# A change to a kernel

A Trainium2 kernel in raw Bass. Each change is traced through the code before it is run; then its result is given, and at the end why.

## The kernel

This version passes the check below. Parts that the changes do not touch are left out, as marked.

~~~python
import concourse.bass as bass
from concourse import mybir
from contextlib import ExitStack
import math
def gnn_kernel(nc, x, src, dst, etype, ew, bases, w_comp, h_bias, W1, b1, out):
    f32, bf16, f16 = mybir.dt.float32, mybir.dt.bfloat16, mybir.dt.float16
    i32, u32, u16 = mybir.dt.int32, mybir.dt.uint32, mybir.dt.uint16
    ALU = mybir.AluOpType
    ACT = mybir.ActivationFunctionType
    AX = mybir.AxisListType
    P = 128
    N, D = x.shape
    E = src.shape[0]
    R, NB = w_comp.shape
    FT = D // P
    NT = -(-N // P)
    XROWS = [min(P, N - P * i) for i in range(NT)]
    EP, EC = 125, E // 125
# ... lines 19 to 22 left out
    HUP = 2.0 ** 11
    ZDOWN = 2.0 ** -27
    FAC = 4096.0
    TN = 64
    HA = NT // 2
    NTI = 2 * NT
    PORDER = [5, 4, 6, 9, 3, 7, 2, 8, 1, 0]
    PAIR = [(2 * p, NTI - 1 - 2 * p) for p in range(NT)]
    PAIR_OF = [t // 2 if t % 2 == 0 else (NTI - 1 - t) // 2 for t in range(NTI)]
    TORDER = [t for p in PORDER for t in sorted(PAIR[p])]
    TROWS = [min(TN, N - TN * t) for t in range(NTI)]
    ROWS = [TN + TROWS[b] for a, b in PAIR]
    assert all(TROWS[a] == TN for a, b in PAIR)
    COL = [0] * NT
# ... lines 37 to 43 left out
        lo, hi = (math.sqrt(min(TN * k, N) / N) for k in (i, i + 1))
        return hi - lo
    SLOTS = [-(-int(E * share(i) + 2.0 * math.sqrt(E * share(i) * (1 - share(i)))) // P) for i in TORDER]
    WIN = [min(TN, 3 + math.ceil(1.2 * P * 2 * math.sqrt(N * min(TN * (i + 1), N)) / E)) for i in TORDER]
    S0 = [sum(SLOTS[:r]) for r in range(NTI)]
    SL = sum(SLOTS)
    LAST = [S0[r] + SLOTS[r] - 1 for r in range(NTI)]
    TILE_AT = [r for r in range(NTI) for _ in range(SLOTS[r])]
    C0 = -(-SL // P)
    SLP = C0 * P
    REP = 14
# ... lines 55 to 57 left out
    BQ = 4
    BATCHES = [(s, min(BQ, S0[r] + SLOTS[r] - s), r) for r in range(NTI) for s in range(S0[r], S0[r] + SLOTS[r], BQ)]
    BATCH_AT = [n for n, (s, k, r) in enumerate(BATCHES) for _ in range(k)]
    SRING = 3
    WPACK, WBITS, WLOAD = 4, 6, 6
    assert TN <= 1 << WBITS
    VB = 8
    VN = SLP // VB
    NVAL = -(-SL // VB)
    VEARLY = 3
    FOUR = P // R
    SPG = VB // FOUR
# ... lines 70 to 75 stand in the diff
    EKEPT = [(QL - 1, q, t) for q in range(EARLY_I[QL - 1]) for t in range(2)]
    TAIL = [PORDER[QL - 1], PORDER[QL]] + PORDER[0:QL - 1]
    H0 = S0[NTI - 2]
# ... lines 79 to 83 left out
    xbase_d = nc.dram_tensor("x_base", [N, D], f32, kind="Internal").ap()
    x1_d = nc.dram_tensor("x_layer1", [N, D], f32, kind="Internal").ap()
    types_d = nc.dram_tensor("types_by_slot", [SLP, P], bf16, kind="Internal").ap()
    cext_d = nc.dram_tensor("counts_any_order", [2, P, NT * N], f16, kind="Internal").ap()
    ctx = ExitStack()
    with ctx:
        def sb(name, shape, dt):
            return ctx.enter_context(nc.sbuf_tensor(name, shape, dt))
        def sem(name):
            return ctx.enter_context(nc.semaphore(name))
# ... lines 94 to 103 left out
        C = room_c[:, :].bitcast(f16).rearrange("p (a d) -> p a d", a=NT)
# ... lines 105 to 108 left out
        x1_t = sb("x1_t", [P, 2, D], f32)
# ... lines 110 to 113 left out
        dloc = sb("dloc", [P, SLV], bf16)
        code = sb("code", [P, SLV], bf16)
        srcs = sb("srcs", [P, SLV], u32)
        wtT = sb("wtT", [P, SLV], f32)
        types = sb("types", [P, TRING, SPG * P], bf16)
        slots = sb("slots", [1, SLP // WPACK], i32)
# ... lines 120 to 126 left out
        wparts = sb("wparts", [P, 3, 4 * NB], bf16)
        rel = sb("rel", [P, 1], f32)
        ident = sb("ident", [P, P], f32)
        ident_b = ident[:, :].bitcast(bf16).rearrange("p (c k) -> p c k", k=2)[:, :, 1]
        ones = sb("ones", [P, P], f32)
# ... lines 132 to 136 left out
        part_f, zeros, eps_t, eps0_t = (column[:, k:k + 1] for k in range(4))
        stats = sb("stats", [P, 6], f32)
        mv = sb("mv", [P, NT, 2], f32)
        rstd = sb("rstd", [P, NT], f32)
        nmr = sb("nmr", [P, NT], f32)
# ... lines 142 to 146 left out
        SQ_EW, SQ_WC, SQ_W, SQ_B, SQ_BASE, NSQ = 0, 1, 2, 3, 4, 4 + NB
        sq = sb("sq", [P, NSQ], f32)
        sq_max = sb("sq_max", [P, 1], f32)
        sq_all = sb("sq_all", [P, NSQ], f32)
        sq_diag = sb("sq_diag", [P, NSQ], f32)
        SC_V, SC_W, SC_U, SC_BASE, NSC = range(5)
# ... lines 153 to 156 left out
        scale, unscale = scale_i[:, :].bitcast(f32), unscale_i[:, :].bitcast(f32)
        unscale_x = sb("unscale_x", [P, 1], f32)
        def carve(words, at=0):
            state = [at]
            def take(dt, n):
                a = state[0]
                state[0] += n if dt in (f32, i32, u32) else -(-n // 2)
                assert state[0] <= words.shape[1], (state[0], words.shape)
                return words[:, a:state[0]].bitcast(dt)
            return take
        take_z, take_u, take_c = carve(zt_words[0]), carve(u_t[:, :, :].rearrange("p t d -> p (t d)")), carve(room_c[:, :])
        x_in = take_u(f32, NT * D).rearrange("p (t d) -> p t d", d=D)
# ... lines 169 to 177 left out
        part_i = take_z(i32, 1)
        blk_i = take_z(i32, 1)
        ident_fac = take_z(bf16, 2 * P).rearrange("p (s c) -> p s c", s=2)
        blk, wc, wbm = take_z(f32, 1), take_z(f32, NB), take_z(f32, 4)
        wblk = take_z(f32, 4 * NB).rearrange("p (t b) -> p t b", b=NB)
        take_w = carve(w1t[:, :, :, :].rearrange("p s f o -> p (s f o)").bitcast(f32))
        padr = take_w(f32, C0 * P * 4).rearrange("p (c e k) -> p c e k", c=C0, k=4)
# ... lines 185 to 190 left out
        v3, base_p, win_p, off_f, w_f, bw_f, low_f = (take_w(f32, C0) for _ in range(7))
        offs = take_w(u32, C0)
        iota_f = take_w(f32, P)
        take_h = carve(x1_t[:, :, :].rearrange("p k d -> p (k d)"))
        e_src, e_dst, e_typ = (take_h(i32, EC)[0:EP, :] for _ in range(3))
        take_h2 = carve(h_t[:, :])
        e_wt = take_h2(f32, EC)[0:EP, :]
        typ16 = take_h2(bf16, C0 * P).rearrange("p (c e) -> p c e", c=C0)
        take_h3 = carve(hT_t[:, :, :, :].rearrange("p s f n -> p (s f n)").bitcast(f32))
        e_nxt = take_h3(i32, EC)[0:EP, :]
        viol_s = take_h3(f32, 1)[0:EP, :]
# ... lines 202 to 210 stand in the diff
        gap_max = take_g(f32, SL)[0:1, :]
        assert all(TROWS[i] == TN for i in TORDER[:-1])
        rec = rec_w[0:EP, :].rearrange("p (c k) -> p c k", k=4)
        NSAME = SL - REP
        row_f, same, pack_f = rec_w[0:1, 0:SLP], rec_w[0:1, SLP:3 * SLP], rec_w[0:1, 3 * SLP:3 * SLP + SLP // WPACK]
        hops = same[:, NSAME:NSAME + SL + 1]
# ... lines 217 to 225 stand in the diff
        def table_of(i):
            return table_z[0:XROWS[i], i, :, :] if i < TZ else table_c[0:XROWS[i], i - TZ, :, :]
# ... lines 228 to 256 stand in the diff
            STEPS[HIST_AT + 7 + 12 * k].append(("hist", k))
# ... lines 258 to 264 stand in the diff
            t_done, t_free, t_ready, t_last = [], 0.0, {}, 0.0
            extra = [0.0] * (SL + NV)
# ... lines 267 to 357 left out
        s_enxt = sem("s_enxt")
        s_edges = sem("s_edges")
        s_wc = sem("s_wc")
        s_brow = sem("s_brow")
        s_xin = [sem(f"s_xin{i}") for i in range(NT)]
# ... lines 363 to 370 left out
        s_xbase = sem("s_xbase")
# ... lines 372 to 374 left out
        s_padr = sem("s_padr")
        s_loc = sem("s_loc")
        s_slotmm = sem("s_slotmm")
        s_tr = sem("s_tr")
        s_have = sem("s_have")
        s_gap = sem("s_gap")
        s_okmm = sem("s_okmm")
        s_flag = sem("s_flag")
        s_srcs = sem("s_srcs")
# ... lines 384 to 392 stand in the diff
        s_stat0 = sem("s_stat0")
        s_sd0 = sem("s_sd0")
# ... lines 395 to 401 stand in the diff
        s_types = [sem(f"s_types{k}") for k in range(TRING)]
# ... lines 403 to 405 left out
        s_vsum = sem("s_vsum")
        s_valf = sem("s_valf")
        s_valhi = sem("s_valhi")
        s_val = sem("s_val")
# ... lines 410 to 422 left out
        s_sqb = sem("s_sqb")
# ... lines 424 to 478 left out
        def shared_free(eng, use):
            n = SHARED.index(use)
            kind, k = SHARED[n - 1] if n else ("first", 0)
            if kind == "look":
                eng.wait_ge(s_vsum, k + 1)
            elif kind == "turn":
                eng.wait_ge(s_hlo, k + 1)
            elif kind == "proj":
                eng.wait_ge(s_ub, k + 1)
            elif kind == "wt":
                eng.wait_ge(s_wlo, k + 1)
# ... lines 490 to 498 stand in the diff
            return u_t[:, q, :].bitcast(f16)[:, D * s:D * (s + 1)]
# ... lines 500 to 536 left out
        def _(sp):
            for lo, hi in ECUT:
                sp.dma_start(e_dst[lo:hi, :], dst.rearrange("(p c) -> p c", p=EP)[lo:hi, :]).then_inc(s_edst, 16)
            for lo, hi in ECUT:
                sp.dma_start(e_typ[lo:hi, :], etype.rearrange("(p c) -> p c", p=EP)[lo:hi, :]).then_inc(s_edges, 16)
            for i in range(NT):
# ... lines 543 to 560 stand in the diff
                for t in range(FOUR):
                    s = VB * v + SPG * t
# ... lines 563 to 589 stand in the diff
            any_order = sp.value_load(flag[0:1, 0:1], min_val=0, max_val=1)
            with sp.If(any_order > 0):
                sp.wait_ge(s_xbase, 16 * NT)
# ... lines 593 to 605 left out
            def load_x(q):
                for d, n, p in halves(PORDER[q]):
# ... lines 608 to 616 stand in the diff
                sp.wait_ge(s_x1, q + 1)
                for d, n, p in halves(PORDER[q]):
                    sp.dma_start(x1_d[d:d + n, :], x1_t[p:p + n, q % 2, :]).then_inc(s_x1_out[q % 2], 16)
# ... lines 620 to 647 left out
        def _(pool):
# ... lines 649 to 665 left out
            for r in range(NTI):
                last = g.memset(gap_max[:, LAST[r]:LAST[r] + 1], float(WIN[r] - TN if r + 1 < NTI else TN - TROWS[TORDER[r]]))
# ... lines 668 to 670 left out
            for c in range(C0):
# ... lines 672 to 678 stand in the diff
            pool.wait_ge(s_tab0, 16 * (NT + 3))
# ... lines 680 to 705 left out
        def _(act):
# ... lines 707 to 709 left out
            for lo, hi in ECUT:
                act.dma_start(e_wt[lo:hi, :], ew.rearrange("(p c) k -> p (c k)", p=EP)[lo:hi, :]).then_inc(s_edges, 16)
            act.wait_ge(s_fill, 1)
            for lo, hi in ((0, 112), (112, EP - 1)):
# ... lines 714 to 722 stand in the diff
            for k, t in ((0, e_src), (2, e_typ), (3, e_wt)):
                a.copy(rec[:, :, k], t).then_inc(s_rec, 1)
            act.wait_ge(s_rec, 5)
# ... lines 726 to 747 stand in the diff
                a.copy(val_parts[:, VB * v:VB * (v + 1), :, 1].rearrange("p (t j) b -> p j t b", j=SPG),
# ... lines 749 to 751 left out
            def squares_of(n):
                if n < NB:
                    act.wait_ge(s_bin[n], 16)
                    t, k = base_in[:, n + 2, :, :].rearrange("p f o -> p (f o)"), SQ_BASE + n
# ... lines 756 to 766 stand in the diff
# ... lines 767 to 782 left out
            def flush(r):
# ... lines 784 to 793 left out
                for k in range(2):
                    a.copy(C[:, HA * k:HA * (k + 1), at:at + n],
# ... lines 796 to 807 stand in the diff
                r = ROWS[PORDER[q]]
                act.wait_ge(s_stat1, q + 1)
                a.activation(rstd[0:r, q:q + 1], mv[0:r, q, 1:2], ACT.Sqrt, bias=eps_t[0:r, :]).then_inc(s_sd1, 1)
# ... lines 811 to 867 left out
        def _(dve):
            v = nc.vector
            chain = [0]
            def link(ins):
                ins.then_inc(s_link, 1)
                chain[0] += 1
                dve.wait_ge(s_link, chain[0])
# ... lines 875 to 907 left out
            def moments0(i):
                r = XROWS[i]
# ... lines 910 to 917 stand in the diff
            v.tensor_copy(d_v[:, 0:1], a_v[:, 0:1])
            link(v.tensor_tensor(d_v[:, 1:NTI], a_v[:, 1:NTI], a_v[:, 0:NTI - 1], ALU.subtract))
            link(v.tensor_tensor(prod, steps, d_v.unsqueeze(1).to_broadcast([P, C0, NTI]), ALU.mult))
            link(v.reduce_sum(off_f, prod, AX.X))
# ... lines 922 to 998 stand in the diff
                link(v.tensor_scalar(he, bd.bitcast(i32), 23, None, ALU.logical_shift_right))
                link(v.tensor_scalar(he, he, 3.0, None, ALU.add))
                link(v.tensor_scalar(he, he, 1, None, ALU.logical_shift_right))
                v.tensor_scalar(sc, he, -1.0, 127.0 + 79.0, ALU.mult, ALU.add)
                link(v.tensor_scalar(us, he, 127.0 - 79.0, None, ALU.add))
# ... lines 1004 to 1022 stand in the diff
                    there = types[:, 0, :]
                elif k < TAHEAD:
                    dve.wait_ge(s_types_a, 16 * FOUR)
                    there = types_a[:, k - 1, :]
                else:
                    dve.wait_ge(s_types[k % TRING], 16 * FOUR * (len(range(k % TRING, k + 1, TRING)) - len([
                        j for j in range(1, TAHEAD) if j % TRING == k % TRING])))
                    there = types[:, k % TRING, :]
                if k >= 2:
                    dve.wait_ge(s_look, k - 1)
                v.tensor_scalar(oh_t[:, k % 2, :, :].rearrange("p j e -> p (j e)"), there, rel[:, :], None,
                                ALU.is_equal).then_inc(s_oht, 1)
            def values_full(k):
                dve.wait_ge(s_look, k + 1)
                if k >= 2:
                    dve.wait_ge(s_val, k - 1)
                v.reduce_sum(val_f[:, k % 2, :, :].rearrange("p (j t) b -> p j (t b)", t=4),
                             PS[:, MB, 0:3 * VB * NB].rearrange("p (j s c) -> p j c s", s=3, c=4 * NB), AX.X).then_inc(s_vsum, 1)
                dve.wait_ge(s_vsum, k + 1)
                full = val_f[:, k % 2, :, :].rearrange("p (j t) b -> p j t b", j=SPG)
                v.tensor_tensor(full, full, wtT[:, VB * k:VB * (k + 1)].rearrange("p (t j) -> p j t", j=SPG).unsqueeze(3).to_broadcast(
                    [P, SPG, FOUR, NB]), ALU.mult).then_inc(s_valf, 1)
            def values_low(k):
                hi, lo = (val_parts[:, VB * k:VB * (k + 1), :, s].rearrange("p (t j) b -> p j t b", j=SPG) for s in (1, 0))
                dve.wait_ge(s_valhi, k + 1)
# ... lines 1048 to 1074 stand in the diff
                w = WIN[r]
                there = n % SRING
# ... lines 1077 to 1088 left out
                v.tensor_tensor(sel[:, there, 0:k, 0:NB * w].rearrange("p k (b d) -> p k b d", b=NB),
                                mask.unsqueeze(2).to_broadcast([P, k, NB, w]),
                                val[:, s:s + k, :].unsqueeze(3).to_broadcast([P, k, NB, w]), ALU.mult).then_inc(s_sel, 1)
# ... lines 1092 to 1097 stand in the diff
            dve.wait_ge(s_flag, 1)
# ... lines 1099 to 1170 left out
            def own(r):
# ... lines 1172 to 1181 left out
                    dve.wait_ge(s_deg, r)
# ... lines 1183 to 1199 stand in the diff
                                       base_hl[:, n, 0, :, :], ALU.mult, ALU.subtract).then_inc(s_blo, 1)
# ... lines 1201 to 1281 left out
            for s in range(VEND):
# ... lines 1283 to 1287 left out
                for kind, k in STEPS[s]:
# ... lines 1289 to 1292 left out
                    elif kind == "types":
                        one_hot_types(k)
# ... lines 1295 to 1304 stand in the diff
                        split_w(k)
                    elif kind == "x1":
# ... lines 1307 to 1350 left out
        def _(pe):
            mm, tr = nc.tensor.matmul, nc.tensor.transpose
            pe.wait_ge(s_ohlt, NTI)
            pe.wait_ge(s_ident, 1)
            for j in range(EC // 20):
                last = mm(PS[:, 0, 0:NTI * 20], ones_b[0:EP, :], oh_lt[:, :, 20 * j:20 * (j + 1)], start=(j == 0),
# ... lines 1357 to 1369 stand in the diff
            last.then_inc(s_slotmm, 1)
            for bank, field in ((1, 1), (2, 0), (3, 3)):
# ... lines 1372 to 1378 stand in the diff
            mm(PS[:, 0, 2:3], ones[0:1, :], bad, start=True, stop=True).then_inc(s_okmm, 1)
            def look(k):
                shared_free(pe, ("look", k))
                pe.wait_ge(s_oht, k + 1)
                for j in range(VB // 4):
                    last = mm(PS[:, MB, 12 * NB * j:12 * NB * (j + 1)], oh_t[:, k % 2, j, :],
# ... lines 1385 to 1540 left out
            for s in range(VEND):
# ... lines 1542 to 1544 left out
                for kind, k in STEPS[s]:
# ... lines 1546 to 1556 stand in the diff
                        turn(k)
                    elif kind == "proj":
# ... lines 1559 to 1604 left out
def kernel(**inputs):
# ... lines 1606 to 1611 left out
    for name in _INS:
        a = _np.ascontiguousarray(inputs[name])
        arrays[f"in_{name}_dram"] = a
        args.append(nc.dram_tensor(f"in_{name}_dram", a.shape, _mybir.dt.from_np(a.dtype), kind="ExternalInput").ap())
# ... lines 1616 to 1620 left out
~~~

## The check

Each version is built for the chip and then run in the instruction-level simulator with its race detector on. The run must end, and the outputs must be finite and agree with the reference within bounds. A version can fail by a data race, a semaphore race, a deadlock, NaN or inf, wrong values, a read of memory that it has not written, or a refusal by the build. The simulator fills memory that was never written with NaN and refuses most reads of bytes that still belong to an earlier tile.

## Change 1, to the kernel above

~~~diff
--- before.py
+++ after.py
@@ -70,6 +70,8 @@
     TRING = 3
     TAHEAD = 8
     SLV = NVAL * VB
+    CE, LNA = 24, 4
+    assert VB * VEARLY <= CE
     QL = NT - 1
     EARLY_I = [QL - 1 if e < 3 else QL for e in range(QL)]
     EITEMS = [(e, q, t) for e in range(QL - 1) for q in range(EARLY_I[e]) for t in range(2)]
@@ -202,9 +204,6 @@
         b_row = sel[:, :, :, :].rearrange("p r k c -> p (r k c)")[0:1, 0:D]
         squares = val[:, :, :].rearrange("p t b -> p (t b)")
         junk = squares[:, SLV * NB - FT * D // 2:].bitcast(bf16)
-        take_v = carve(squares[:, 0:SLV * NB - FT * D // 2], VEARLY * VB * NB)
-        side_f, tile_f = take_v(f32, SLV), take_v(f32, SLV)
-        tile_s = take_v(u32, SLV)
         take_g = carve(gath_flat.bitcast(f32))
         viol = take_g(f32, EC)[0:EP, :]
         rec_w = take_g(f32, EC * 4)
@@ -217,9 +216,12 @@
         bad = same[:, 2 * SLP - 1:]
         assert NSAME + SL + 1 < 2 * SLP
         take_g = carve(gath_flat.bitcast(f32), 5 * ROW // 2)
-        win_c, valid, dloc_f, code_f = (take_g(f32, SLV) for _ in range(4))
+        win_c, valid, dloc_f = (take_g(f32, SLV) for _ in range(3))
         have, ok3 = take_g(f32, 1), take_g(f32, 3)
         ok = take_g(f32, 1)
+        first_u, first_t, first_s = (take_g(u32 if k == 0 else f32, CE) for k in range(3))
+        take_x = carve(x1_t[:, :, :].rearrange("p k d -> p (k d)"))
+        rest_u, rest_t, rest_s = (take_x(u32 if k == 0 else f32, SLV - CE) for k in range(3))
         PS = ctx.enter_context(nc.psum_tensor("PS", [P, 8, D], f32))
         CB, PB, MB, PB2 = 4, 5, 6, 7
         PBANK = [(PB, PB2)[q % 2] for q in range(NT)]
@@ -228,29 +230,31 @@
         def zbank(f):
             return PS[:, f, :].rearrange("p (b n) -> p b n", n=TN)
         NV = 20
-        LOWS, BEARLY = NT, 5
         STEPS = [[] for _ in range(SL + NV)]
         PROD = [[] for _ in range(SL + NV)]
         EARLY = [[] for _ in range(SL + NV)]
         NM = 3 * NB * FT
-        SQ_SETUP, SC_AT, BS_AT, WT_AT = BEARLY, 15, 17, 42
-        SQ_AT = [0, 3, 8, 13]
+        SQ_SETUP, SC_AT, WT_AT = 4, [6, 36], 40
+        BS_AT = [8, 10, 12, 14, 17, 19, 21, 23]
+        SQ_AT = [0, 0, 0, 1, 34]
         for r in range(NTI):
             STEPS[LAST[r]].append(("flush", r))
             STEPS[LAST[r] + (3 if r + 1 < NTI else 1)].append(("own", r))
         for n in range(NB):
-            STEPS[BS_AT + 5 * n // 2].append(("bsplit", n))
+            STEPS[BS_AT[n]].append(("bsplit", n))
         for n in range(SQ_SETUP, NB):
             STEPS[SQ_AT[n - SQ_SETUP]].append(("sqb", n))
         STEPS[SQ_AT[NB - SQ_SETUP]].append(("sqw", 0))
-        STEPS[SC_AT].append(("largest", 0))
-        STEPS[SC_AT + 1].append(("scale", 0))
+        STEPS[2].append(("codes", 0))
+        for n, at in enumerate(SC_AT):
+            STEPS[at].append(("largest", n + 1))
+            STEPS[at + 1].append(("scale", n + 1))
         for f in range(FT):
             STEPS[WT_AT + f].append(("wt", f))
         for v in range(VEARLY, NVAL):
             STEPS[VB * v - 23].append(("types", v))
             STEPS[VB * v - 18].append(("look", v))
-        HIST_AT = 46
+        HIST_AT = 150
         STEPS[HIST_AT].append(("hprep", 0))
         for k in range(NHIST):
             STEPS[HIST_AT + 4 + 12 * k].append(("hones", k))
@@ -258,7 +262,7 @@
         DEG_AT = LAST[NTI - 3] + 4
         STEPS[DEG_AT].append(("deg", 0))
         def place_products():
-            GATHER, LAND, FREE, READY, RESERVE, FIRST = 5.8, 12.0, 14.0, 15.0, 14, 30
+            GATHER, LAND, FREE, READY, RESERVE, FIRST = 5.8, 12.0, 14.0, 15.0, 14, 26
             def edge_units(s):
                 return 12 * (NB * WIN[TILE_AT[s]] / D + 0.02) + 0.4
             t_pe = t_g = 0.0
@@ -384,9 +388,10 @@
         s_cols = sem("s_cols")
         s_sq0 = sem("s_sq0")
         s_zero_sq = sem("s_zero_sq")
-        s_sqt = [sem("s_sqt0"), sem("s_sqt1")]
-        s_sqd = [sem("s_sqd0"), sem("s_sqd1")]
-        s_sqall = [sem("s_sqall0"), sem("s_sqall1")]
+        s_sqt = sem("s_sqt")
+        s_sqd = sem("s_sqd")
+        s_sqall = sem("s_sqall")
+        s_copied = sem("s_copied")
         s_sqread = sem("s_sqread")
         s_scaled = sem("s_scaled")
         s_wparts = sem("s_wparts")
@@ -395,7 +400,7 @@
         s_nmr0 = sem("s_nmr0")
         s_h0 = sem("s_h0")
         s_h0hi = sem("s_h0hi")
-        s_h0lo = sem("s_h0lo")
+        s_typ16 = sem("s_typ16")
         s_h0lo_pool = sem("s_h0lo_pool")
         s_tab0 = sem("s_tab0")
         s_typd = sem("s_typd")
@@ -490,9 +495,9 @@
             elif kind == "hist":
                 eng.wait_ge(s_histd, k + 1)
             elif kind == "largest":
-                eng.wait_ge(s_sqd[1], 1)
+                eng.wait_ge(s_sqd, k + 1)
             else:
-                eng.wait_ge(s_sqread, 1 if kind == "first" else 2)
+                eng.wait_ge(s_sqread, k + 1)
         def u_full(q):
             return u_t[:, q + 1, :] if q + 1 < NT else h_t[:, :]
         def u_part(q, s):
@@ -543,18 +548,15 @@
                 sp.dma_start(x_in[0:XROWS[i], i, :], x[P * i:P * i + XROWS[i], :]).then_inc(s_xin[i], 16)
             def load_base(n):
                 sp.dma_start(base_in[:, n + 2, :, :], bases[n, :, :].rearrange("(f p) o -> p f o", p=P)).then_inc(s_bin[n], 16)
+            load_base(0)
+            load_base(1)
+            sp.wait_ge(s_padr, 16 * C0)
             sp.wait_ge(s_ident_fac, 4)
             for lo, hi, side in ((0, HA, 0), (HA, NT - 1, 1)):
                 sp.dma_start(tab0_d[P * lo:P * hi, 2 * D:ROW].rearrange("(t p) c -> p t c", p=P).bitcast(bf16),
                              ident_fac[:, side, :].unsqueeze(1).to_broadcast([P, hi - lo, P])).then_inc(s_tab0, 16)
             sp.dma_start(tab0_d[P * (NT - 1):N, 2 * D:ROW].bitcast(bf16), ident_fac[0:XROWS[NT - 1], 1, :]).then_inc(s_tab0, 16)
-            for i in range(NT):
-                sp.wait_ge(s_xin[i], 16)
-                sp.dma_start(xbase_d[P * i:P * i + XROWS[i], :], x_in[0:XROWS[i], i, :]).then_inc(s_xbase, 16)
-            load_base(0)
-            sp.wait_ge(s_padr, 16 * C0)
-            for n in range(1, BEARLY):
-                load_base(n)
+            load_base(2)
             def load_types(v):
                 if v:
                     sp.wait_ge(s_oht, v - TRING + 1 if v >= TAHEAD + TRING else 1)
@@ -563,27 +565,26 @@
                     sp.dma_start(types[R * t:R * (t + 1), v % TRING, :],
                                  types_d[s:s + SPG, :].rearrange("(p j) e -> p (j e)", p=1).to_broadcast([R, SPG * P])).then_inc(
                                      s_types[v % TRING], 16)
-            sp.wait_ge(s_loc, 2 * C0)
-            for c in range(C0):
-                sp.dma_start(types_d[P * c:P * (c + 1), :], typ16[:, c, :]).then_inc(s_typd, 16)
             for i in range(NT):
-                if i == 4:
-                    sp.wait_ge(s_typd, 16 * C0)
-                    load_types(0)
-                if i < LOWS:
-                    sp.wait_ge(s_h0lo_pool, i + 1)
-                else:
-                    sp.wait_ge(s_h0lo, i - LOWS + 1)
+                if i == 7:
+                    sp.wait_ge(s_typ16, C0)
+                    for c in range(C0):
+                        sp.dma_start(types_d[P * c:P * (c + 1), :], typ16[:, c, :]).then_inc(s_typd, 16)
+                sp.wait_ge(s_h0lo_pool, i + 1)
                 sp.dma_start(tab0_d[P * i:P * i + XROWS[i], 0:2 * D],
                              table_of(i).rearrange("p s d -> p (s d)")).then_inc(s_tab0, 16)
+            sp.wait_ge(s_typd, 16 * C0)
+            load_types(0)
             sp.wait_ge(s_tr, 3)
             for t in range(FOUR):
                 s = VB + SPG * t
                 sp.dma_start(types_a[R * t:R * (t + 1), :, :],
                              types_d[VB:VB * TAHEAD, :].rearrange("(v s) e -> v s e", s=VB)[:, SPG * t:SPG * (t + 1), :].rearrange(
                                  "v s e -> v (s e)").unsqueeze(0).to_broadcast([R, TAHEAD - 1, SPG * P])).then_inc(s_types_a, 16)
-            for n in range(BEARLY, NB):
+            for n in range(3, NB):
                 load_base(n)
+            for i in range(NT):
+                sp.dma_start(xbase_d[P * i:P * i + XROWS[i], :], x[P * i:P * i + XROWS[i], :]).then_inc(s_xbase, 16)
             sp.dma_start(hb_t[:, :], h_bias.rearrange("(p d) -> p d", p=1).to_broadcast([P, D])).then_inc(s_bias, 16)
             sp.dma_start(b1_t[:, :], b1.rearrange("(p d) -> p d", p=1).to_broadcast([P, D])).then_inc(s_bias, 16)
             sp.wait_ge(s_flag, 1)
@@ -608,9 +609,10 @@
                     sp.dma_start(x1_t[p:p + n, q % 2, :], xbase_d[d:d + n, :]).then_inc(s_xb[q % 2], 16)
             sp.wait_ge(s_tab0, 16 * (NT + 3))
             sp.dma_start(w_in, W1.rearrange("(c p) i -> p c i", p=P)).then_inc(s_win, 16)
-            sp.wait_ge(s_xbase, 16 * NT)
             for v in range(TAHEAD, TAHEAD + TRING):
                 load_types(v)
+            sp.wait_ge(s_xbase, 16 * NT)
+            sp.wait_ge(s_cols, 2)
             load_x(0)
             load_x(1)
             def keep_x1(q):
@@ -672,7 +674,7 @@
                 pool.indirect_dma_start(
                     out=padr[:, c, :, :].rearrange("p e k -> p (e k)"), out_offset=None, in_=rec_d[:, :],
                     in_offset=bass.IndirectOffsetOnAxis(ap=offs[:, c:c + 1], axis=0)).then_inc(s_padr, 16)
-            for i in range(LOWS):
+            for i in range(NT):
                 pool.wait_ge(s_h0hi, i + 1)
                 t = table_of(i)
                 g.tensor_tensor(t[:, 1, :], x_in[0:XROWS[i], i, :], t[:, 0, :], ALU.subtract).then_inc(s_h0lo_pool, 1)
@@ -714,9 +716,6 @@
                 act.dma_start(e_nxt[lo:hi, :],
                               dst[1 + EC * lo:1 + EC * hi].rearrange("(p c) -> p c", c=EC)).then_inc(s_enxt, 16)
             act.dma_start(e_nxt[EP - 1:EP, 0:EC - 1], dst[1 + (EP - 1) * EC:E].rearrange("(p c) -> p c", p=1)).then_inc(s_enxt, 16)
-            for t in range(4):
-                act.dma_start(wc[R * t:R * (t + 1), :], w_comp[:, :]).then_inc(s_wc, 16)
-            act.dma_start(b_row, b1.rearrange("(p d) -> p d", p=1)).then_inc(s_brow, 16)
             act.wait_ge(s_edst, 32)
             a.copy(rec[:, :, 1], e_dst).then_inc(s_rec, 1)
             act.wait_ge(s_edges, 96)
@@ -726,22 +725,36 @@
             for lo, hi in ECUT:
                 act.dma_start(rec_d[0:E, :].rearrange("(p c) k -> p (c k)", p=EP)[lo:hi, :], rec_w[lo:hi, :]).then_inc(s_rec_out, 16)
             act.dma_start(rec_d[E:E + P, :], past).then_inc(s_rec_out, 16)
-            act.wait_ge(s_zero_sq, 1)
-            act.wait_ge(s_brow, 16)
-            a.activation(squares[0:1, 0:D], b_row, ACT.Square, accum_out=sq[0:1, SQ_B:SQ_B + 1]).then_inc(s_sq0, 1)
-            act.wait_ge(s_stat0, 1)
-            a.activation(rstd[:, :], mv[:, :, 1], ACT.Sqrt, bias=eps0_t[:, :], scale=HUP ** -2).then_inc(s_sd0, 1)
-            act.wait_ge(s_nmr0, 1)
-            act.wait_ge(s_xbase, 16 * NT)
+            for t in range(4):
+                act.dma_start(wc[R * t:R * (t + 1), :], w_comp[:, :]).then_inc(s_wc, 16)
+            act.dma_start(b_row, b1.rearrange("(p d) -> p d", p=1)).then_inc(s_brow, 16)
+            def spread0(n, lo, hi):
+                act.wait_ge(s_stat0, n)
+                a.activation(rstd[:, lo:hi], mv[:, lo:hi, 1], ACT.Sqrt, bias=eps0_t[:, :], scale=HUP ** -2).then_inc(s_sd0, 1)
             def high(i):
                 act.wait_ge(s_h0, i + 1)
                 a.copy(table_of(i)[:, 0, :], x_in[0:XROWS[i], i, :]).then_inc(s_h0hi, 1)
-            for i in range(NT):
+            def normal0(i):
                 r = XROWS[i]
                 a.activation(x_in[0:r, i, :], x_in[0:r, i, :], ACT.Relu, bias=nmr[0:r, i:i + 1],
                              scale=rstd[0:r, i:i + 1]).then_inc(s_h0, 1)
                 if i:
                     high(i - 1)
+            spread0(1, 0, LNA)
+            act.wait_ge(s_nmr0, 1)
+            for i in range(LNA):
+                normal0(i)
+            act.wait_ge(s_zero_sq, 1)
+            act.wait_ge(s_brow, 16)
+            a.activation(squares[0:1, 0:D], b_row, ACT.Square, accum_out=sq[0:1, SQ_B:SQ_B + 1]).then_inc(s_sq0, 1)
+            spread0(2, LNA, NT)
+            act.wait_ge(s_nmr0, 2)
+            for i in range(LNA, NT):
+                normal0(i)
+                if i == 7:
+                    act.wait_ge(s_padr, 16 * C0)
+                    for c in range(C0):
+                        a.copy(typ16[:, c, :], padr[:, c, :, 2]).then_inc(s_typ16, 1)
             high(NT - 1)
             def val_hi(v):
                 act.wait_ge(s_valf, v + 1)
@@ -756,11 +769,23 @@
                 else:
                     act.wait_ge(s_win, 16)
                     t, k = w_in.rearrange("p c i -> p (c i)"), SQ_W
+                if n == NB:
+                    act.wait_ge(s_sqt, 2)
                 if n:
                     act.wait_ge(s_sqb, n)
                 a.activation(junk, t, ACT.Square, accum_out=sq[:, k:k + 1]).then_inc(s_sqb, 1)
-            act.wait_ge(s_sqt[0], 1)
-            for n in range(SQ_SETUP):
+            act.wait_ge(s_sqt, 1)
+            squares_of(0)
+            act.wait_ge(s_slotmm, 1)
+            a.copy(row_f, PS[0:1, PB, 0:SLP]).then_inc(s_copied, 1)
+            act.wait_ge(s_tr, 1)
+            a.copy(dloc_f, PS[:, 1, 0:SLV]).then_inc(s_copied, 1)
+            act.wait_ge(s_tr, 2)
+            a.copy(srcs[:, :], PS[:, 2, 0:SLV]).then_inc(s_srcs, 1)
+            act.wait_ge(s_tr, 3)
+            act.wait_ge(s_scaled, 1)
+            a.activation(wtT[:, :], PS[:, 3, 0:SLV], ACT.Copy, scale=scale[:, SC_V:SC_V + 1]).then_inc(s_copied, 1)
+            for n in range(1, SQ_SETUP):
                 squares_of(n)
             for v in range(VEARLY):
                 val_hi(v)
@@ -796,12 +821,14 @@
                            c_i[:, k, :].rearrange("p (a d) -> p a d", d=TN)[:, :, 0:n]).then_inc(s_cst, 1)
             def split_base(n):
                 if n == 0:
-                    act.wait_ge(s_scaled, 1)
+                    act.wait_ge(s_scaled, 2)
                 if n >= 2:
                     act.wait_ge(s_blo, n - 1)
                 a.activation(base_hl[:, n, 0, :, :], base_in[:, n + 2, :, :], ACT.Copy,
                              scale=scale[:, SC_BASE:SC_BASE + 1]).then_inc(s_bhi, 1)
             def split_w(f):
+                if f == 0:
+                    act.wait_ge(s_scaled, 3)
                 act.wait_ge(s_wtr, f + 1)
                 a.activation(w1t[:, 0, f, :], PS[:, MB, :], ACT.Copy, scale=scale[:, SC_W:SC_W + 1]).then_inc(s_whi, 1)
             def normalise(q):
@@ -910,8 +937,9 @@
                 dve.wait_ge(s_xin[i], 16)
                 link(v.bn_stats(stats[0:r, :], x_in[0:r, i, :]))
                 link(v.bn_aggr(mv[0:r, i, :], stats[0:r, :]))
-            moments0(0)
-            moments0(1)
+            for i in range(LNA):
+                moments0(i)
+            v.memset(stats[:, :], 0.0).then_inc(s_stat0, 1)
             dve.wait_ge(s_cntmm, 1)
             link(v.reduce_sum(cnt_v, PS[:, 0, 0:NTI * 20].rearrange("p (r c) -> p r c", c=20), AX.X))
             link(v.scalar_tensor_tensor(a_v, start_v, -float(P), cnt_v, ALU.mult, ALU.add))
@@ -922,77 +950,28 @@
             link(v.scalar_tensor_tensor(off_f, v3, float(P), off_f, ALU.mult, ALU.add))
             link(v.tensor_scalar(off_f, off_f, float(E), 0.0, ALU.min, ALU.max))
             v.tensor_copy(offs, off_f).then_inc(s_offs, 1)
-            for i in range(2, NT):
+            def spread0(n, lo, hi):
+                dve.wait_ge(s_sd0, n)
+                link(v.reciprocal(rstd[:, lo:hi], rstd[:, lo:hi]))
+                v.scalar_tensor_tensor(nmr[:, lo:hi], mv[:, lo:hi, 0], -1.0, rstd[:, lo:hi], ALU.mult, ALU.mult).then_inc(s_nmr0, 1)
+            spread0(1, 0, LNA)
+            for i in range(LNA, NT):
                 moments0(i)
             v.memset(stats[:, :], 0.0).then_inc(s_stat0, 1)
             dve.wait_ge(s_edges, 96)
+            dve.wait_ge(s_zero_sq, 1)
             v.tensor_reduce(sq[0:EP, SQ_EW:SQ_EW + 1], e_wt, AX.X, ALU.max, apply_absolute_value=True)
             dve.wait_ge(s_wc, 64)
             v.tensor_reduce(sq[:, SQ_WC:SQ_WC + 1], wc, AX.X, ALU.max, apply_absolute_value=True).then_inc(s_sq0, 1)
-            dve.wait_ge(s_sd0, 1)
-            link(v.reciprocal(rstd[:, :], rstd[:, :]))
-            v.scalar_tensor_tensor(nmr[:, :], mv[:, :, 0], -1.0, rstd[:, :], ALU.mult, ALU.mult).then_inc(s_nmr0, 1)
-            link(v.tensor_scalar(blk_i, part_i, R.bit_length() - 1, None, ALU.logical_shift_right))
-            link(v.tensor_copy(blk, blk_i))
-            dve.wait_ge(s_padr, 16 * C0)
-            v.tensor_copy(low_f, padr[:, :, 0, 1])
-            link(v.tensor_tensor(w_f, padr[:, :, 0, 1], base_p, ALU.subtract))
-            link(v.tensor_scalar(bw_f, win_p, -1.0, float(TN), ALU.mult, ALU.add))
-            link(v.tensor_tensor(w_f, w_f, bw_f, ALU.min))
-            link(v.tensor_scalar(w_f, w_f, 0.0, None, ALU.max))
-            link(v.tensor_tensor(bw_f, base_p, w_f, ALU.add))
-            for c in range(C0):
-                v.tensor_scalar(padr[:, c, :, 1], padr[:, c, :, 1], bw_f[:, c:c + 1], None, ALU.subtract).then_inc(s_loc, 1)
-            for c in range(C0):
-                v.tensor_copy(typ16[:, c, :], padr[:, c, :, 2]).then_inc(s_loc, 1)
-            def low(i):
-                dve.wait_ge(s_h0hi, i + 1)
-                t = table_of(i)
-                v.tensor_tensor(t[:, 1, :], x_in[0:XROWS[i], i, :], t[:, 0, :], ALU.subtract).then_inc(s_h0lo, 1)
+            spread0(2, LNA, NT)
             def columns_max(n):
-                dve.wait_ge(s_sqt[n], 1)
+                dve.wait_ge(s_sqt, n + 1)
                 link(v.tensor_reduce(sq_max[0:NSQ, :], PS[0:NSQ, MB, 0:P], AX.X, ALU.max))
-                v.tensor_scalar(sq_diag[0:NSQ, :], ident[0:NSQ, 0:NSQ], sq_max[0:NSQ, :], None, ALU.mult).then_inc(s_sqd[n], 1)
+                v.tensor_scalar(sq_diag[0:NSQ, :], ident[0:NSQ, 0:NSQ], sq_max[0:NSQ, :], None, ALU.mult).then_inc(s_sqd, 1)
             def columns_read(n):
-                dve.wait_ge(s_sqall[n], 1)
+                dve.wait_ge(s_sqall, n + 1)
                 v.tensor_copy(sq_all[:, :], PS[:, MB, 0:NSQ]).then_inc(s_sqread, 1)
                 dve.wait_ge(s_sqread, n + 1)
-            columns_max(0)
-            dve.wait_ge(s_enxt, 48)
-            link(v.tensor_tensor(viol, e_dst, e_nxt, ALU.is_gt))
-            v.reduce_sum(viol_s, viol, AX.X)
-            link(v.scalar_tensor_tensor(rel[:, :], blk, -float(R), part_f[:, :], ALU.mult, ALU.add))
-            link(v.tensor_scalar(wbm, iota_f[:, 0:4], blk, None, ALU.is_equal))
-            link(v.tensor_tensor(wblk, wc.unsqueeze(1).to_broadcast([P, 4, NB]),
-                                 wbm.unsqueeze(2).to_broadcast([P, 4, NB]), ALU.mult))
-            for s in range(3):
-                part = wparts[:, s, :].rearrange("p (t b) -> p t b", b=NB)
-                if s < 2:
-                    link(v.tensor_copy(part, wblk))
-                    link(v.tensor_tensor(wblk, wblk, part, ALU.subtract))
-                else:
-                    v.tensor_copy(part, wblk).then_inc(s_wparts, 1)
-            dve.wait_ge(s_slotmm, 1)
-            begins = PS[0:1, CB, 0:SLP].rearrange("p (g k) -> p g k", k=WPACK)
-            link(v.tensor_copy(pack_f, begins[:, :, WPACK - 1]))
-            for k in reversed(range(WPACK - 1)):
-                there = pack_f if k else slots[0:1, :]
-                link(v.scalar_tensor_tensor(there, pack_f, float(1 << WBITS), begins[:, :, k], ALU.mult, ALU.add))
-            link(v.tensor_copy(row_f, PS[0:1, PB, 0:SLP]))
-            v.tensor_tensor(same[:, 0:NSAME], row_f[:, REP:SL], row_f[:, 0:NSAME], ALU.is_equal)
-            dve.wait_ge(s_tr, 1)
-            link(v.tensor_copy(dloc_f, PS[:, 1, 0:SLV]))
-            link(v.tensor_tensor(valid, dloc_f, win_c, ALU.is_lt))
-            link(v.reduce_sum(have, valid[:, 0:SL], AX.X))
-            v.tensor_scalar(have, have, -float(E) / P, None, ALU.add).then_inc(s_have, 1)
-            dve.wait_ge(s_tr, 2)
-            v.tensor_copy(srcs[:, :], PS[:, 2, 0:SLV]).then_inc(s_srcs, 1)
-            begin = PS[0:1, CB, 0:SL + 1]
-            dve.wait_ge(s_gap, 1)
-            v.tensor_copy(hops[:, SL:SL + 1], begin[:, 0:1])
-            link(v.tensor_tensor(hops[:, 0:SL], begin[:, 1:SL + 1], gap_max, ALU.subtract))
-            link(v.tensor_tensor(hops[:, 0:SL], hops[:, 0:SL], begin[:, 0:SL], ALU.is_gt))
-            v.reduce_sum(bad, same[:, 0:NSAME + SL + 1], AX.X).then_inc(s_have, 1)
             def powers(lo, hi):
                 bd, he, sc, us = (t[:, lo:hi] for t in (bound, half_e, scale_i, unscale_i))
                 link(v.tensor_scalar(bd, bd, 1e-36, 1e36, ALU.max, ALU.min))
@@ -1004,19 +983,80 @@
                 v.tensor_scalar(sc, sc, 23, None, ALU.logical_shift_left)
                 link(v.tensor_scalar(us, us, 23, None, ALU.logical_shift_left))
             HH = 1.001 * D
+            link(v.tensor_scalar(blk_i, part_i, R.bit_length() - 1, None, ALU.logical_shift_right))
+            link(v.tensor_copy(blk, blk_i))
+            link(v.scalar_tensor_tensor(rel[:, :], blk, -float(R), part_f[:, :], ALU.mult, ALU.add))
+            link(v.tensor_scalar(wbm, iota_f[:, 0:4], blk, None, ALU.is_equal))
+            link(v.tensor_tensor(wblk, wc.unsqueeze(1).to_broadcast([P, 4, NB]),
+                                 wbm.unsqueeze(2).to_broadcast([P, 4, NB]), ALU.mult))
+            columns_max(0)
+            for s in range(3):
+                part = wparts[:, s, :].rearrange("p (t b) -> p t b", b=NB)
+                if s < 2:
+                    link(v.tensor_copy(part, wblk))
+                    link(v.tensor_tensor(wblk, wblk, part, ALU.subtract))
+                else:
+                    v.tensor_copy(part, wblk).then_inc(s_wparts, 1)
+            dve.wait_ge(s_padr, 16 * C0)
+            v.tensor_copy(low_f, padr[:, :, 0, 1])
+            link(v.tensor_tensor(w_f, padr[:, :, 0, 1], base_p, ALU.subtract))
+            link(v.tensor_scalar(bw_f, win_p, -1.0, float(TN), ALU.mult, ALU.add))
+            link(v.tensor_tensor(w_f, w_f, bw_f, ALU.min))
+            link(v.tensor_scalar(w_f, w_f, 0.0, None, ALU.max))
+            link(v.tensor_tensor(bw_f, base_p, w_f, ALU.add))
+            for c in range(C0):
+                v.tensor_scalar(padr[:, c, :, 1], padr[:, c, :, 1], bw_f[:, c:c + 1], None, ALU.subtract).then_inc(s_loc, 1)
             columns_read(0)
             link(v.tensor_scalar(sq_max[:, :], sq_all[:, SQ_EW:SQ_EW + 1], sq_all[:, SQ_WC:SQ_WC + 1], None, ALU.mult))
-            dve.wait_ge(s_tr, 3)
-            v.tensor_copy(wtT[:, :], PS[:, 3, 0:SLV])
             link(v.tensor_tensor(bound[:, SC_V:SC_V + 1], sq_max[:, :], sq_max[:, :], ALU.mult))
+            powers(SC_V, SC_V + 1)
+            v.memset(sq_max[:, :], 0.0).then_inc(s_scaled, 1)
+            dve.wait_ge(s_slotmm, 1)
+            begins = PS[0:1, CB, 0:SLP].rearrange("p (g k) -> p g k", k=WPACK)
+            link(v.tensor_copy(pack_f, begins[:, :, WPACK - 1]))
+            for k in reversed(range(WPACK - 1)):
+                there = pack_f if k else slots[0:1, :]
+                link(v.scalar_tensor_tensor(there, pack_f, float(1 << WBITS), begins[:, :, k], ALU.mult, ALU.add))
+            dve.wait_ge(s_copied, 1)
+            v.tensor_tensor(same[:, 0:NSAME], row_f[:, REP:SL], row_f[:, 0:NSAME], ALU.is_equal)
+            begin = PS[0:1, CB, 0:SL + 1]
+            dve.wait_ge(s_gap, 1)
+            v.tensor_copy(hops[:, SL:SL + 1], begin[:, 0:1])
+            link(v.tensor_tensor(hops[:, 0:SL], begin[:, 1:SL + 1], gap_max, ALU.subtract))
+            link(v.tensor_tensor(hops[:, 0:SL], hops[:, 0:SL], begin[:, 0:SL], ALU.is_gt))
+            v.reduce_sum(bad, same[:, 0:NSAME + SL + 1], AX.X).then_inc(s_have, 1)
+            dve.wait_ge(s_enxt, 48)
+            link(v.tensor_tensor(viol, e_dst, e_nxt, ALU.is_gt))
+            v.reduce_sum(viol_s, viol, AX.X)
+            dve.wait_ge(s_copied, 2)
+            link(v.tensor_tensor(valid, dloc_f, win_c, ALU.is_lt))
+            link(v.reduce_sum(have, valid[:, 0:SL], AX.X))
+            v.tensor_scalar(have, have, -float(E) / P, None, ALU.add).then_inc(s_have, 1)
+            def code_tiles(lo, hi, u, t, s):
+                link(v.tensor_scalar(u, srcs[:, lo:hi], P.bit_length() - 1, None, ALU.logical_shift_right))
+                link(v.tensor_copy(t, u))
+                link(v.tensor_scalar(u, srcs[:, lo:hi], TN.bit_length() - 1, 1, ALU.logical_shift_right, ALU.bitwise_and))
+                link(v.tensor_copy(s, u))
+                link(v.tensor_scalar(s, s, -2.0, 1.0, ALU.mult, ALU.add))
+                h = u.bitcast(f32)
+                link(v.tensor_scalar(h, t, HA - 0.5, -float(HA), ALU.is_gt, ALU.mult))
+                link(v.scalar_tensor_tensor(t, t, -float(HA // 2), h, ALU.add, ALU.add))
+                link(v.tensor_tensor(t, t, s, ALU.mult))
+            def code_columns(lo, hi, t):
+                for r in range(NTI):
+                    a, b = max(lo, S0[r]), min(hi, S0[r] + SLOTS[r] if r + 1 < NTI else SLV)
+                    if a < b:
+                        last = v.tensor_scalar(t[:, a - lo:b - lo], t[:, a - lo:b - lo], float(HA // 2), float(WIN[r]),
+                                               ALU.add, ALU.mult)
+                link(last)
+                link(v.scalar_tensor_tensor(t, dloc[:, lo:hi], 0.0, t, ALU.is_gt, ALU.mult))
+                v.tensor_tensor(code[:, lo:hi], t, dloc[:, lo:hi], ALU.add).then_inc(s_cols, 1)
+            dve.wait_ge(s_srcs, 1)
+            code_tiles(0, CE, first_u, first_t, first_s)
             dve.wait_ge(s_okmm, 1)
             link(v.tensor_scalar(ok3, PS[:, 0, 0:3], 0.0, None, ALU.is_equal))
             link(v.tensor_reduce(ok, ok3, AX.X, ALU.min))
             v.tensor_scalar(flag[0:1, :], ok[0:1, :], -1.0, 1.0, ALU.mult, ALU.add).then_inc(s_flag, 1)
-            for i in range(LOWS, NT):
-                low(i)
-            powers(SC_V, SC_V + 1)
-            link(v.tensor_scalar(wtT[:, :], wtT[:, :], scale[:, SC_V:SC_V + 1], None, ALU.mult))
             def one_hot_types(k):
                 if k == 0:
                     dve.wait_ge(s_types[0], 16 * FOUR)
@@ -1048,27 +1088,15 @@
                 v.tensor_tensor(lo, val_f[:, k % 2, :, :].rearrange("p (j t) b -> p j t b", j=SPG), hi,
                                 ALU.subtract).then_inc(s_val, 1)
             one_hot_types(0)
-            link(v.tensor_scalar(tile_s, srcs[:, :], P.bit_length() - 1, None, ALU.logical_shift_right))
-            link(v.tensor_copy(tile_f, tile_s))
+            one_hot_types(1)
+            link(v.tensor_scalar(valid, valid, ok, None, ALU.mult))
+            dve.wait_ge(s_copied, 3)
             values_full(0)
-            link(v.tensor_scalar(tile_s, srcs[:, :], TN.bit_length() - 1, 1, ALU.logical_shift_right, ALU.bitwise_and))
-            one_hot_types(1)
-            link(v.tensor_copy(side_f, tile_s))
-            link(v.tensor_scalar(code_f, tile_f, HA - 0.5, -float(HA), ALU.is_gt, ALU.mult))
+            link(v.scalar_tensor_tensor(dloc[:, :], dloc_f, 1.0, valid, ALU.add, ALU.mult))
+            code_columns(0, CE, first_t)
+            values_low(0)
             values_full(1)
-            link(v.scalar_tensor_tensor(tile_f, tile_f, -float(HA // 2), code_f, ALU.add, ALU.add))
             one_hot_types(2)
-            link(v.tensor_scalar(side_f, side_f, -2.0, 1.0, ALU.mult, ALU.add))
-            link(v.tensor_tensor(tile_f, tile_f, side_f, ALU.mult))
-            values_low(0)
-            values_full(2)
-            values_low(1)
-            link(v.scalar_tensor_tensor(tile_f, tile_f, float(HA // 2), win_c, ALU.add, ALU.mult))
-            link(v.tensor_tensor(code_f, tile_f, dloc_f, ALU.add))
-            link(v.tensor_scalar(valid, valid, ok, None, ALU.mult))
-            v.scalar_tensor_tensor(dloc[:, :], dloc_f, 1.0, valid, ALU.add, ALU.mult)
-            v.scalar_tensor_tensor(code[:, :], code_f, 1.0, valid, ALU.add, ALU.mult).then_inc(s_cols, 1)
-            values_low(2)
             dve.wait_ge(s_cols, 1)
             def select(n):
                 s, k, r = BATCHES[n]
@@ -1092,6 +1120,10 @@
             sent = 0
             while sent < SRING:
                 s, k, r = BATCHES[sent]
+                if (s + k - 1) // VB == 1 and s // VB == 1 and (sent == 0 or (BATCHES[sent - 1][0] + BATCHES[sent - 1][1] - 1) // VB == 0):
+                    values_low(1)
+                    values_full(2)
+                    values_low(2)
                 dve.wait_ge(s_val, (s + k - 1) // VB + 1)
                 select(sent)
                 sent += 1
@@ -1183,17 +1215,21 @@
                 v.reduce_sum(deg_p[:, :], C[:, :, col:col + n], AX.X).then_inc(s_degp, 1)
                 dve.wait_ge(s_degp, r + 1)
                 v.tensor_tensor(deg[:, :], deg[:, :], deg_p[:, :], ALU.add).then_inc(s_deg, 1)
-            def scales():
+            def scales_base():
                 columns_read(1)
                 link(v.tensor_reduce(bound[:, SC_BASE:SC_BASE + 1], sq_all[:, SQ_BASE:SQ_BASE + NB], AX.X, ALU.max))
+                powers(SC_BASE, SC_BASE + 1)
+                v.tensor_scalar(unscale_x[:, :], unscale[:, SC_V:SC_V + 1], unscale[:, SC_BASE:SC_BASE + 1],
+                                1.0 / (HUP * ZDOWN), ALU.mult, ALU.mult).then_inc(s_scaled, 1)
+                dve.wait_ge(s_scaled, 2)
+            def scales_w():
+                columns_read(2)
                 v.tensor_copy(bound[:, SC_W:SC_W + 1], sq_all[:, SQ_W:SQ_W + 1])
                 link(v.scalar_tensor_tensor(bound[:, SC_U:SC_U + 1], sq_all[:, SQ_W:SQ_W + 1], HH, sq_all[:, SQ_B:SQ_B + 1],
                                             ALU.mult, ALU.add))
                 link(v.tensor_scalar(bound[:, SC_U:SC_U + 1], bound[:, SC_U:SC_U + 1], 2.0, None, ALU.mult))
-                powers(SC_W, NSC)
-                v.tensor_scalar(unscale_x[:, :], unscale[:, SC_V:SC_V + 1], unscale[:, SC_BASE:SC_BASE + 1],
-                                1.0 / (HUP * ZDOWN), ALU.mult, ALU.mult).then_inc(s_scaled, 1)
-                dve.wait_ge(s_scaled, 1)
+                powers(SC_W, SC_U + 1)
+                v.memset(sq_max[:, :], 0.0).then_inc(s_scaled, 1)
             def split_base(n):
                 dve.wait_ge(s_bhi, n + 1)
                 v.scalar_tensor_tensor(base_hl[:, n, 1, :, :], base_in[:, n + 2, :, :], scale[:, SC_BASE:SC_BASE + 1],
@@ -1295,10 +1331,17 @@
                     elif kind == "look":
                         values_full(k)
                         values_low(k)
+                    elif kind == "codes":
+                        code_tiles(CE, SLV, rest_u, rest_t, rest_s)
+                        code_columns(CE, SLV, rest_t)
+                        dve.wait_ge(s_cols, 2)
                     elif kind == "largest":
-                        columns_max(1)
+                        columns_max(k)
                     elif kind == "scale":
-                        scales()
+                        if k == 1:
+                            scales_base()
+                        else:
+                            scales_w()
                     elif kind == "bsplit":
                         split_base(k)
                     elif kind == "wt":
@@ -1357,13 +1400,14 @@
                           stop=(j == EC // 20 - 1))
             last.then_inc(s_cntmm, 1)
             def columns_of(n):
-                tr(PS[0:NSQ, MB, 0:P], sq[:, :], ident[:, :]).then_inc(s_sqt[n], 1)
+                tr(PS[0:NSQ, MB, 0:P], sq[:, :], ident[:, :]).then_inc(s_sqt, 1)
             def largest(n):
-                pe.wait_ge(s_sqd[n], 1)
-                mm(PS[:, MB, 0:NSQ], ones[0:NSQ, :], sq_diag[0:NSQ, :], start=True, stop=True).then_inc(s_sqall[n], 1)
+                pe.wait_ge(s_sqd, n + 1)
+                mm(PS[:, MB, 0:NSQ], ones[0:NSQ, :], sq_diag[0:NSQ, :], start=True, stop=True).then_inc(s_sqall, 1)
             pe.wait_ge(s_sq0, 2)
             columns_of(0)
-            pe.wait_ge(s_loc, 2 * C0)
+            largest(0)
+            pe.wait_ge(s_loc, C0)
             for c in range(C0):
                 mm(PS[0:1, CB, P * c:P * (c + 1)], w_f[:, c:c + 1], ident[:, :], start=True, stop=True)
                 last = mm(PS[0:1, PB, P * c:P * (c + 1)], low_f[:, c:c + 1], ident[:, :], start=True, stop=True)
@@ -1372,7 +1416,6 @@
                 for c in range(C0):
                     last = tr(PS[:, bank, P * c:P * (c + 1)], padr[:, c, :, field], ident[:, :])
                 last.then_inc(s_tr, 1)
-            largest(0)
             pe.wait_ge(s_have, 2)
             mm(PS[:, 0, 0:1], ones[:, :], have, start=True, stop=True)
             mm(PS[:, 0, 1:2], ones[0:EP, :], viol_s, start=True, stop=True)
@@ -1546,11 +1589,11 @@
                     if kind == "look":
                         look(k)
                     elif kind == "largest":
-                        shared_free(pe, ("largest", 0))
-                        pe.wait_ge(s_sqb, NB + 1)
-                        columns_of(1)
+                        shared_free(pe, ("largest", k))
+                        pe.wait_ge(s_sqb, NB if k == 1 else NB + 1)
+                        columns_of(k)
                     elif kind == "scale":
-                        largest(1)
+                        largest(k)
                     elif kind == "wt":
                         turn_w(k)
                     elif kind == "turn":
~~~

### Trace

**1. Hunks, in order.**
- `CE, LNA = 24, 4` added.
- `take_v` scratch in `val` removed.
- `code_f` dropped; `first_*` (24 words each) carved in `gath_flat`, `rest_*` in `x1_t`.
- Schedule: `SC_AT = [6, 36]`, `BS_AT`, `SQ_AT`, `codes` at step 2, `WT_AT` 40, `HIST_AT` 150.
- `FIRST` 30 to 26.
- `s_sqt`, `s_sqd`, `s_sqall` become counters; `s_copied`, `s_typ16` added; `s_h0lo` removed.
- `shared_free` waits `s_sqd`, `s_sqread` at `k + 1`.
- SP: bases 0 and 1 first; `types_d` stores wait `s_typ16`; `xbase_d` copied from `x`; `s_cols >= 2` before `load_x`.
- Pool computes all low halves.
- ACT: `wc`, `b_row` loads later; layer norm in two groups; writes `typ16`; reads banks PB, 1, 2, 3; new `s_scaled` waits.
- DVE: setup reordered; `code_tiles`, `code_columns`; early values inside the `sent` loop; `scales_base`, `scales_w`.
- PE: `largest(0)` earlier; `s_loc >= C0`; `largest` and `scale` take `k`.

**2. Does the split layer norm close a cycle?** DVE runs moments 0 to 3 (`s_stat0` 1). ACT runs the Sqrt on columns 0:4 (`s_sd0` 1), and DVE writes `nmr` (`s_nmr0` 1). Tiles 4 to 9 repeat this with value 2. ACT's in-place Relu on `x_in[i]` follows `s_nmr0`, hence the `bn_stats` read of that tile. ACT's `s_padr` wait at `i == 7` needs `offs`, which DVE writes before its first `spread0`, and the `rec_d` stores, which ACT issued earlier. No cycle forms.

**3. The removed `act.wait_ge(s_xbase, ...)`.** It kept the Relu behind the DMA that read `x_in`. The copy now reads `x` in DRAM, so that reader is gone. `load_x(0)` still follows `sp.wait_ge(s_xbase, 16 * NT)`.

**4. `typ16` and `padr`.** ACT reads `padr[:, c, :, 2]` after `s_padr`. DVE writes only field 1, which is other bytes. SP waits `s_typ16 >= C0` before the stores and `s_typd >= 16 * C0` before `load_types(0)`. `s_loc` now gets `C0` increments, and PE waits for `C0`. The counts agree.

**5. Setup use of MB (bank 6).** PE waits `s_sq0 >= 2`, transposes (`s_sqt` 1), and DVE's `columns_max(0)` gives `s_sqd` 1. `largest(0)` gives `s_sqall` 1, and `columns_read(0)` gives `s_sqread` 1. `look(0)` has predecessor `("first", 0)` and waits `s_sqread >= 1`. Each access is chained to the one before.

**6. ACT's reads of banks 5, 1, 2, 3.** They wait `s_slotmm` and `s_tr` 1, 2, 3, while PE is writing a later bank. DVE meanwhile reads CB (bank 4) and bank 0. Could PE overwrite these banks early? DVE waits `s_copied` 1 and 2, `s_srcs`, and `s_copied` 3 before `values_full(0)`, hence before any `s_sel` increment. PE's slot matmuls are left out. `wtT` waits `s_scaled >= 1`, which is incremented after the last `link` of `powers`.

**7. Do the early values get issued?** If the first tile has more than 8 slots, the batches start at s = 0, 4, 8. `E` and `N` are not printed, so this is assumed. At `sent = 2`, `s // VB == 1` and the previous batch ends at slot 7, so `values_low(1)`, `values_full(2)` and `values_low(2)` are issued before the wait `s_val >= 2`. `val_hi(1)` sits behind `squares_of(3)`, whose base SP loads after `s_tr >= 3`. That wait depends on nothing later in DVE's stream.

**8. `rest_*` in `x1_t`.** It takes `3 * (SLV - 24)` of 1024 words, and `carve` asserts the fit. It overlaps `e_src`, `e_dst`, `e_typ`. DVE's read of `e_dst` is linked earlier, and ACT's copies precede `s_padr`. `load_x` overwrites it only after `s_cols >= 2`. Each of `u`, `t`, `s` is written before it is read. For valid slots, `code = t + dloc` with `dloc = dloc_f + 1` equals the old `code_f + 1`.

**9. The `sq` columns.** Bases 4 to 7 are squared at steps 0, 0, 0, 1, so `s_sqb` reaches 8, which `largest` 1 awaits. The `SQ_W` write at step 34 waits `s_sqt >= 2`, after the step-6 transpose has read `sq`. `largest` 2 waits for 9. `powers` covers columns 0, 3 and 1:3 across the three calls.

**10. What shares MB around steps 6 and 7?** `look` v is placed at `VB * v - 18`: v = 3 gives 6, v = 4 gives 14, v = 6 gives 30, v = 7 gives 38. In the passing version `largest` (15) and `scale` (16) fell between looks 14 and 22. Now `STEPS[6]` receives `("largest", 1)` and then, from the later loop, `("look", 3)`. `STEPS[7]` holds `("scale", 1)`.

**11. PE and DVE over those steps.**
- PE, step 6: `columns_of(1)` writes MB (`s_sqt` 2).
- DVE: `columns_max(1)` reads it (`s_sqd` 2).
- PE: `look(3)` waits `s_sqd >= 2` through `shared_free`, then writes `PS[:, MB, 12 * NB * j:12 * NB * (j + 1)]` for j = 0, 1, starting at column 0.
- DVE: `values_full(3)` waits `s_look >= 4` and reads `PS[:, MB, 0:3 * VB * NB]` (`s_vsum` 4).
- PE, step 7: the branch `elif kind == "scale": largest(k)` calls no `shared_free`. Its one wait, `pe.wait_ge(s_sqd, n + 1)` with value 2, was already met. It writes `PS[:, MB, 0:NSQ]` on all 128 partitions.

Does anything hold that write until `s_vsum >= 4`? No printed line does. Slot 7 belongs to batch 1, which is selected before the loop, so a wait on `s_sel` there is met earlier than `values_full(3)`. The per-slot lines of PE's loop and the construction of `SHARED` are left out. The PE write and the DVE read cover the same columns with no semaphore between them. The Trainium skill, page "PSUM — Partial Sum Buffer", states that a TensorE write and a VectorE read on one bank and quadrant at once raise a collision error and give wrong data. The write can also replace look 3's first columns before DVE sums them.

**12. The second pair.** `largest` 2 is at step 36 and `scale` 2 at 37, with looks at 30 and 38 and `wt` from 40. Nothing lies between them. Look 7 follows `("scale", 2)` and waits `s_sqread >= 3`, which matches the third `columns_read`.

**13. Remaining places.** `load_base(0)` and `load_base(1)` now precede the `s_padr` wait. The allocation of `base_in` is left out. `first_*` lies in the gather ring, and Pool's gather waits are left out. `junk` at step 34 overlaps the last `FT * D // 2` words of `val`, which are filled only by late looks.

**14. Weighing.** The build conditions and setup waits trace through without a cycle. The missing order of step 11 is structural: it holds on every schedule, because no increment after DVE's read of look 3 is awaited before `largest(1)`. Wrong values for slots 24 onward would show only at the end of the run. The items of step 13 rest on unseen lines and are merely possible. The expected first failure is a data race on bank 6 between `largest(1)` and `values_full(3)`.

Verdict before the run: it fails with a data race (chance of passing: 9 in 100).

### Result

The version failed with a data race.

~~~text
PsumBankConflict: PSUM bank conflict (core 0): PE WRITE(PS) and the earlier DVE READ(PS) both use PSUM bank 6, partitions 0-31, and nothing orders them: the earlier instruction is DVE instruction #204 and engine PE is only synchronized with DVE instructions through #203.
Prior Instruction I-3284 : DVE TensorReduce wait:S[s_val]>=2 out=[dt.float32@val_f_set+64:[[128, 128], [1, 64]]] in=[dt.float32@PS_set+3072:[[4096, 128], [96, 2], [1, 32], [32, 3]]] op=AluOpType.add axis=AxisListType.X  update:S[s_vsum]++1
Current Instruction I-5679 :  PE Matmult wait:S[s_sqd]>=2 out=[dt.float32@PS_set+3072:[[4096, 128], [1, 12]]] in=[dt.float32@sq_diag_set:[[12, 12], [1, 12]], dt.float32@ones_set:[[128, 12], [1, 128]]] start_tensor_calc=True stop_tensor_calc=True tile_size=(32, 128) tile_position=(0, 0)  update:S[s_sqall]++1
~~~

## Trying a fix

Step 11 found this fault. PE's Matmult, waiting `s_sqd` >= 2, is `largest(1)`. DVE #204 is `values_full(3)`'s reduction of bank 6, while PE is synchronized only through #203. The `scale` branch needs its SHARED predecessor's release; `shared_free` supplies it for both passes.

~~~diff
--- before.py
+++ after.py
@@ -1594,4 +1594,5 @@
                         columns_of(k)
                     elif kind == "scale":
+                        shared_free(pe, ("scale", k))
                         largest(k)
                     elif kind == "wt":
~~~

For scale 1 the predecessor should be look 3, so PE waits `s_vsum` >= 4 before writing MB; DVE reaches that reduction before `columns_read(1)`, so no cycle appears. For scale 2 the wait follows whatever stands before it. `SHARED` is left out, but the `s_sqread` branch makes scale entries likely. Hidden faults remain possible in the gather-ring scratch and the later base splits, since the first run stopped at this conflict. Chance of passing: 74 in 100.

The patched version passed the check.

The run confirms that the added `shared_free` cures the conflict without moving a step; the patched version was not run on a chip. It guessed that the left-out `SHARED` puts look 3 directly before scale 1. The run fits that but does not print the list. The guard also covers scale 2, which no run tested alone. It gives up PE's freedom to issue `largest(1)` before DVE has summed look 3; the new schedule is kept whole.

## Why change 1 failed

The rule comes from the Trainium skill page "PSUM — Partial Sum Buffer": two engines on one bank and quadrant need a semaphore between them. A use by another engine of the same bank and quadrant must therefore be ordered after the use before it.

Before the change, `largest` and `scale` stood in steps 15 and 16 with no look between them. The `scale` branch had no `shared_free` there either, and only the placement protected it.

A chip is exposed too: where the two accesses meet in time, that page gives a collision error and wrong reads, and a write that lands first replaces columns that DVE has yet to sum.

The trace in hindsight. Steps 10 and 11 decided it, naming the exact pair and bank.

Step 14 is false in "slots 24 onward": look 3 covers slots 24 to 31, and the write hits 12 of its 192 columns.

Steps 5, 11 and 12 rested on the left-out `SHARED` and PE loop lines, step 6 on PE's slot matmuls, and step 7 on a guessed tile size. The message settles step 11: PE was not synchronized with DVE's read.

No second fault was named. The doubts of step 13 (`base_in`, `first_*`, `junk`) stand unchanged in the patched version and raised nothing in the simulator.

To carry over. When schedule constants move a two-step use of a shared PSUM bank whose second step takes no guard of its own, list the entries of both steps, and of any step between, in append order. Check that no other user of the bank lands between the two uses, or that the second use waits for that user's last access.
